# A change to a kernel

A Trainium2 kernel in Tile. Each change is traced through the code before it is run; then its result is given, and at the end why.

## The inputs

From the reference program:

~~~python
kernel_name = 'mk_perceiver_d4_seqx_r4_96a312'
~~~

The reference program's inputs, by name, type and shape:

~~~text
x: float32 [8, 64, 256]
ctx_512: float32 [8, 1601, 128]
L0_xattn_ln1_g: float32 [256]
L0_xattn_ln1_b: float32 [256]
L0_xattn_ln2_g: float32 [256]
L0_xattn_ln2_b: float32 [256]
L0_xattn_a1_wq: float32 [16, 256, 32]
L0_xattn_a1_wk: float32 [16, 256, 32]
L0_xattn_a1_wv: float32 [16, 256, 32]
L0_xattn_a1_li1_w: float32 [512, 256]
L0_xattn_a1_li1_b: float32 [256]
L0_xattn_a1_lnx_g: float32 [256]
L0_xattn_a1_lnx_b: float32 [256]
L0_xattn_a1_lny_g: float32 [256]
L0_xattn_a1_lny_b: float32 [256]
L0_xattn_a1_ln3_g: float32 [256]
L0_xattn_a1_ln3_b: float32 [256]
L0_xattn_a1_li2_w: float32 [256, 1024]
L0_xattn_a1_li2_b: float32 [1024]
L0_xattn_a1_li3_w: float32 [1024, 256]
L0_xattn_a1_li3_b: float32 [256]
L0_xattn_a2_wq: float32 [16, 256, 32]
L0_xattn_a2_wk: float32 [16, 128, 32]
L0_xattn_a2_wv: float32 [16, 128, 32]
L0_xattn_a2_li1_w: float32 [512, 256]
L0_xattn_a2_li1_b: float32 [256]
L0_xattn_a2_lnx_g: float32 [256]
L0_xattn_a2_lnx_b: float32 [256]
L0_xattn_a2_lny_g: float32 [128]
L0_xattn_a2_lny_b: float32 [128]
L0_xattn_a2_ln3_g: float32 [256]
L0_xattn_a2_ln3_b: float32 [256]
L0_xattn_a2_li2_w: float32 [256, 1024]
L0_xattn_a2_li2_b: float32 [1024]
L0_xattn_a2_li3_w: float32 [1024, 256]
L0_xattn_a2_li3_b: float32 [256]
L0_attn_Wqkv: float32 [256, 768]
L0_attn_bqkv: float32 [768]
L0_attn_Wo: float32 [256, 256]
L0_attn_bo: float32 [256]
L0_attn_gamma: float32 [256]
L0_attn_beta: float32 [256]
L0_ffn_Wg: float32 [256, 8]
L0_ffn_W1: float32 [8, 256, 352]
L0_ffn_W2: float32 [8, 256, 352]
L0_ffn_W3: float32 [8, 352, 256]
L0_ffn_Ws1: float32 [256, 704]
L0_ffn_Ws2: float32 [256, 704]
L0_ffn_Ws3: float32 [704, 256]
L1_xattn_Wq: float32 [256, 256]
L1_xattn_bq: float32 [256]
L1_xattn_Wk: float32 [128, 256]
L1_xattn_bk: float32 [256]
L1_xattn_Wv: float32 [128, 256]
L1_xattn_bv: float32 [256]
L1_attn_time_decay: float32 [256]
L1_attn_time_first: float32 [256]
L1_attn_time_mix_k: float32 [256]
L1_attn_time_mix_v: float32 [256]
L1_attn_time_mix_r: float32 [256]
L1_attn_Wk: float32 [256, 256]
L1_attn_Wv: float32 [256, 256]
L1_attn_Wr: float32 [256, 256]
L1_attn_Wo: float32 [256, 256]
L1_ffn_w_router: float32 [256, 8]
L1_ffn_w1: float32 [8, 256, 1024]
L1_ffn_w2: float32 [8, 1024, 256]
L1_ffn_bias: float32 [1, 1, 256]
L2_xattn_Wq: float32 [256, 1024]
L2_xattn_Wk: float32 [128, 1024]
L2_xattn_Wv: float32 [128, 1024]
L2_xattn_Wo: float32 [1024, 256]
L2_xattn_bo: float32 [256]
L2_attn_Wq: float32 [256, 256]
L2_attn_Wk: float32 [256, 256]
L2_attn_Wv: float32 [256, 256]
L2_attn_Wu: float32 [256, 256]
L2_attn_bu: float32 [256]
L2_ffn_gate_w: float32 [8, 256]
L2_ffn_w1: float32 [8, 256, 256]
L2_ffn_b1: float32 [8, 256]
L2_ffn_w2: float32 [8, 256, 256]
L2_ffn_b2: float32 [8, 256]
L2_ffn_w3: float32 [8, 256, 256]
L2_ffn_b3: float32 [8, 256]
L2_ffn_sw1: float32 [256, 256]
L2_ffn_sb1: float32 [256]
L2_ffn_sw2: float32 [256, 256]
L2_ffn_sb2: float32 [256]
L2_ffn_sw3: float32 [256, 256]
L2_ffn_sb3: float32 [256]
L3_xattn_Wq: float32 [256, 256]
L3_xattn_Wkv: float32 [512, 128]
L3_xattn_Wo: float32 [256, 256]
L3_attn_Wq: float32 [256, 256]
L3_attn_bq: float32 [256]
L3_attn_Wk: float32 [256, 256]
L3_attn_bk: float32 [256]
L3_attn_Wv: float32 [256, 256]
L3_attn_bv: float32 [256]
L3_attn_Wd: float32 [256, 256]
L3_attn_bd: float32 [256]
L3_ffn_gate_w: float32 [16, 256]
L3_ffn_w_gate_up: float32 [16, 256, 256]
L3_ffn_w_down: float32 [16, 128, 256]
L3_ffn_shared_w_gate: float32 [704, 256]
L3_ffn_shared_w_up: float32 [704, 256]
L3_ffn_shared_w_down: float32 [256, 704]
L3_ffn_shared_gate_w: float32 [1, 256]
~~~

## The kernel

This version passes the check below. Parts that the changes do not touch are left out, as marked.

~~~python
from contextlib import ExitStack
import numpy as np
import concourse.bacc as bacc
import concourse.bass as bass
import concourse.tile as tile
from concourse import mybir
from concourse._compat import with_exitstack
from concourse.bass_utils import run_bass_kernel_spmd
F32 = mybir.dt.float32
AF = mybir.ActivationFunctionType
ALU = mybir.AluOpType
AX = mybir.AxisListType
PSUM = bass.MemoryType.PSUM
P = 128
B, S, C = 8, 64, 256
NT = B * S
NI = NT // P
H = 16
M, CY = 1601, 128
KT = (M + P - 1) // P
# ... lines 21 to 24 left out
def _rows(w):
    k, n = w.shape
    kc = -(-k // P)
    if kc * P != k:
        w = np.concatenate([w, np.zeros((kc * P - k, n), w.dtype)], 0)
    return np.ascontiguousarray(w.reshape(kc, P, n).transpose(1, 0, 2)).reshape(P, kc * n)
def _heads(w):
    return np.ascontiguousarray(w.transpose(1, 0, 2)).reshape(w.shape[1], -1)
# ... lines 33 to 41 left out
def _v_slots(w, d):
    order = [h for pair in _slot_heads(d) for h in pair]
    return np.ascontiguousarray(w.reshape(*w.shape[:-1], H, d)[..., order, :]).reshape(w.shape)
def _o_slots(w, d):
    pairs = _slot_heads(d)
    per = P // d
    order = [pairs[sh * per + s][hh] for sh in range(len(pairs) // per) for hh in range(2) for s in range(per)]
    return np.ascontiguousarray(w.reshape(H, d, -1)[order]).reshape(w.shape)
def _wk_slots(w, d):
    hpc = P // d
    out = np.zeros((P, H, CY), w.dtype)
    for h in range(H):
        r = (h % hpc) * d
        out[r : r + d, h, :] = w[:, h * d : (h + 1) * d].T
    return out.reshape(P, H * CY)
def _wv_slots(w, d):
    hpc = P // d
    out = np.zeros((CY, H, P), w.dtype)
    for h in range(H):
        r = (h % hpc) * d
        out[:, h, r : r + d] = w[:, h * d : (h + 1) * d]
# ... lines 63 to 68 stand in the diff
    p = np.arange(P)
    parts = {}
    parts["ident"] = np.eye(P)
# ... lines 72 to 77 stand in the diff
    pos = np.arange(S, dtype=np.float32)
    sign = np.where(p % 2 == 0, -1.0, 1.0)[:, None]
    inv = (np.float32(1.0) / np.float32(10000.0) ** (np.arange(0, 16, 2, dtype=np.float32) / np.float32(16))).astype(np.float32)
    ang = (pos[:, None] * inv[None, :]).astype(np.float32).astype(np.float64)
    a0 = ang[:, (p % 16) // 2].T
    a0 = np.concatenate([a0] * 4, 1)
    parts["r0c"], parts["r0s"] = np.cos(a0), np.sin(a0) * sign
    th = (np.float32(1.0) / np.float32(10000.0) ** (np.arange(P, dtype=np.float32) / np.float32(P))).astype(np.float32)
    ang = (pos[:, None] * th[None, :]).astype(np.float32).astype(np.float64)
    a2 = [ang[:, (c * P + p) // 2].T for c in (0, 0, 1, 1)]
    parts["r2c"] = np.concatenate([np.cos(a) for a in a2], 1)
    parts["r2s"] = np.concatenate([np.sin(a) * sign for a in a2], 1)
    at, n = {}, 0
    for k, v in parts.items():
        at[k] = (n, v.shape[1])
        n += v.shape[1]
    return np.ascontiguousarray(np.concatenate([np.asarray(v, np.float32) for v in parts.values()], 1)), at
def _layout(z):
    a = {}
    a["x"] = np.ascontiguousarray(z["x"].reshape(NI, P, C).transpose(1, 0, 2)).reshape(P, NI * C)
    ctx = z["ctx_512"]
    pad = np.concatenate([ctx, np.zeros((B, KT * P - M, CY), ctx.dtype)], 1)
    pad = np.concatenate([pad, np.ones((B, KT * P, 1), ctx.dtype)], 2)
    a["cn"] = np.ascontiguousarray(pad.reshape(B, KT, P, CY + 1).transpose(0, 2, 1, 3)).reshape(B, P, KT * (CY + 1))
    a["ct"] = np.ascontiguousarray(ctx.transpose(0, 2, 1))
    f = "L0_xattn_"
    for s, short in ((f + "a1_", "a1"), (f + "a2_", "a2")):
        a[short + "wq"] = _rows(_heads(z[s + "wq"]))
        if short == "a1":
            a["a1wk"] = _rows(_heads(z[s + "wk"]))
            a["a1wv"] = _rows(_v_slots(_heads(z[s + "wv"]), 32))
        else:
            a["a2wk"] = _wk_slots(_heads(z[s + "wk"]), 32)
            a["a2wv"] = _wv_slots(_heads(z[s + "wv"]), 32)
        a[short + "li1"] = _rows(_o_slots(z[s + "li1_w"], 32) if short == "a1" else z[s + "li1_w"])
        a[short + "li2"] = _rows(z[s + "li2_w"])
        a[short + "li3"] = _rows(z[s + "li3_w"])
    w = z["L0_attn_Wqkv"]
    wq, wk, wv = w[:, :C], w[:, C : 2 * C], w[:, 2 * C :]
    a["b0q"] = np.concatenate([_rows(wq), _rows(_swap(wq))], 1)
    a["b0k"] = np.concatenate([_rows(wk), _rows(_swap(wk))], 1)
    a["b0vo"] = np.concatenate([_rows(_v_slots(wv, 16)), _rows(_o_slots(z["L0_attn_Wo"], 16))], 1)
    f = "L0_ffn_"
    a["f0g"] = _rows(z[f + "Wg"])
    a["f0up"] = np.stack([np.concatenate([_rows(u), _rows(v)], 1) for u, v in zip(z[f + "W1"], z[f + "W2"])])
    a["f0dn"] = np.stack([_rows(u) for u in z[f + "W3"]])
    a["f0s1"], a["f0s2"], a["f0s3"] = _rows(z[f + "Ws1"]), _rows(z[f + "Ws2"]), _rows(z[f + "Ws3"])
    f = "L1_xattn_"
    a["x1q"] = _rows(z[f + "Wq"])
    a["x1kv"] = np.concatenate([_rows(np.ascontiguousarray(z[f + "Wk"].T)), z[f + "Wv"]], 1)
    f = "L1_attn_"
    t = {k: _rows(np.ascontiguousarray(z[f + k].T)) for k in ("Wk", "Wv", "Wr", "Wo")}
    a["r1a"] = np.concatenate([t["Wk"], t["Wv"]], 1)
    a["r1b"] = np.concatenate([t["Wr"], t["Wo"]], 1)
    a["f1g"] = _rows(z["L1_ffn_w_router"])
    a["f1up"] = np.stack([_rows(u) for u in z["L1_ffn_w1"]])
    a["f1dn"] = np.stack([_rows(u) for u in z["L1_ffn_w2"]])
    f = "L2_xattn_"
    a["x2q"] = _rows(z[f + "Wq"])
    a["x2k"] = _wk_slots(z[f + "Wk"], 64)
    a["x2v"] = _wv_slots(z[f + "Wv"], 64)
    a["x2o"] = _rows(z[f + "Wo"])
    f = "L2_attn_"
    wq, wk = (np.ascontiguousarray(z[f + k].T) for k in ("Wq", "Wk"))
    wv, wu = (np.ascontiguousarray(z[f + k].T) for k in ("Wv", "Wu"))
    a["b2q"] = np.concatenate([_rows(wq), _rows(_swap(wq))], 1)
    a["b2k"] = np.concatenate([_rows(wk), _rows(_swap(wk))], 1)
    a["b2vo"] = np.concatenate([_rows(_v_slots(wv, 16)), _rows(_o_slots(wu, 16))], 1)
    f = "L2_ffn_"
    a["f2g"] = _rows(np.ascontiguousarray(z[f + "gate_w"].T))
    a["f2w"] = np.stack([
        np.concatenate([_rows(u), _rows(v), _rows(d)], 1)
        for u, v, d in zip(z[f + "w1"], z[f + "w3"], z[f + "w2"])
    ])
    a["f2s"] = np.concatenate([_rows(z[f + k]) for k in ("sw1", "sw3", "sw2")], 1)
# ... lines 153 to 161 stand in the diff
    a["b3vo"] = np.concatenate([_rows(_v_slots(z[f + "Wv"], 16)), _rows(_o_slots(z[f + "Wd"], 16))], 1)
    f = "L3_ffn_"
    gates = np.concatenate([z[f + "gate_w"], z[f + "shared_gate_w"]], 0)
    a["f3g"] = _rows(np.ascontiguousarray(gates.T))
    a["f3w"] = np.stack([
        np.concatenate([_rows(u), _rows(d)], 1) for u, d in zip(z[f + "w_gate_up"], z[f + "w_down"])
    ])
    for k, s in (("f3s1", "shared_w_gate"), ("f3s2", "shared_w_up"), ("f3s3", "shared_w_down")):
        a[k] = _rows(np.ascontiguousarray(z[f + s].T))
    cols = {}
    for s in ("a1", "a2"):
        for k in ("lnx_g", "lnx_b", "lny_g", "lny_b", "ln3_g", "ln3_b", "li2_b"):
            cols[f"{s}{k}"] = z[f"L0_xattn_{s}_{k}"]
    bq = z["L0_attn_bqkv"]
    cols["b0q"], cols["b0k"] = bq[:C], bq[C : 2 * C]
    cols["b0qs"], cols["b0ks"] = _swap(bq[:C]), _swap(bq[C : 2 * C])
    cols["x1bq"], cols["x1bk"] = z["L1_xattn_bq"], z["L1_xattn_bk"]
    for k in ("time_decay", "time_first", "time_mix_k", "time_mix_v", "time_mix_r"):
        cols[k] = z["L1_attn_" + k]
    cols["f2b1"], cols["f2b3"] = z["L2_ffn_b1"].reshape(-1), z["L2_ffn_b3"].reshape(-1)
# ... lines 182 to 184 left out
    at, n, parts = {}, 0, []
    for k, v in cols.items():
        c = _pcol(v)
        at[k] = (n, c.shape[1])
        n += c.shape[1]
        parts.append(c)
    a["cols"] = np.ascontiguousarray(np.concatenate(parts, 1))
    rows = {
# ... lines 193 to 196 left out
        "f1b": "L1_ffn_bias", "x2o": "L2_xattn_bo", "b2u": "L2_attn_bu", "f2sb2": "L2_ffn_sb2", "b3d": "L3_attn_bd",
    }
    rows = {k: z[v].reshape(C) for k, v in rows.items()}
    rows["b0v"], rows["b3v"] = _v_slots(bq[2 * C :], 16), _v_slots(z["L3_attn_bv"], 16)
    a["rows"] = np.ascontiguousarray(np.stack(list(rows.values())))
    a["const"], cat = _constants()
    return a, at, {k: i for i, k in enumerate(rows)}, cat
@with_exitstack
def perceiver(ctx: ExitStack, tc: tile.TileContext, d, col_at, row_at, const_at, out):
    nc = tc.nc
    keep = ctx.enter_context(tc.tile_pool(name="keep", bufs=1))
    wpool = ctx.enter_context(tc.tile_pool(name="w", bufs=6))
    rpool = ctx.enter_context(tc.tile_pool(name="r", bufs=4))
    nat = ctx.enter_context(tc.tile_pool(name="nat", bufs=3))
    small = ctx.enter_context(tc.tile_pool(name="small", bufs=4))
    tpool = ctx.enter_context(tc.tile_pool(name="t", bufs=2))
    X = keep.tile([P, NI, C], F32, tag="X", name="X")
    nc.sync.dma_start(X.rearrange("p i c -> p (i c)"), d["x"])
    const = keep.tile([P, d["const"].shape[1]], F32, tag="const", name="const")
    nc.sync.dma_start(const, d["const"])
    cols = keep.tile([P, d["cols"].shape[1]], F32, tag="cols", name="cols")
# ... lines 218 to 222 left out
    def K(name):
        n, w = const_at[name]
        return const[:, n : n + w]
    def col(name, c=0):
        n, _ = col_at[name]
        return cols[:, n + c : n + c + 1]
    ident = K("ident")
    def weight(name, e=None):
        src = d[name] if e is None else d[name][e]
        n = src.shape[1]
        assert n <= WSLOT, (name, n)
        t = wpool.tile([P, WSLOT], F32, tag="w", name=f"w_{name}_{e}")
        nc.sync.dma_start(t[:, :n], src)
        return t[:, :n]
    def chunks(w, n):
        return w.rearrange("p (k n) -> p k n", n=n)
# ... lines 239 to 244 left out
    def evac(dst, src):
        turn[0] ^= 1
        if turn[0]:
            nc.scalar.copy(dst, src)
        else:
            nc.vector.tensor_copy(dst, src)
# ... lines 251 to 258 left out
    def normed(src, name="xn"):
        dst = nat.tile([P, NI, C], F32, tag="nat", name=name)
        for i in range(NI):
            normed_tile(dst[:, i, :], src[:, i, :])
        return dst
    def bc_rows(r):
        return r.unsqueeze(1).to_broadcast([P, NI, C])
    def transposed(ps, src, *affines):
        pairs = affines or (None,)
        dsts = [tpool.tile([P, C // P, NT], F32, tag="T", name="T") for _ in pairs]
        for c in range(C // P):
            t = ps.tile([P, 512], F32, tag="ps", name="pst")
            for i in range(NI):
                nc.tensor.transpose(t[:, i * P : (i + 1) * P], src[:, i, c * P : (c + 1) * P], ident)
            for dst, pair in zip(dsts, pairs):
                if pair is None:
                    evac(dst[:, c, :], t)
                else:
                    nc.vector.tensor_scalar(dst[:, c, :], t, col(pair[0], c), col(pair[1], c), ALU.mult, ALU.add)
        return dsts if affines else dsts[0]
    def lin_T(ps, w, src, n, done, size=None):
        kc = src.shape[1]
        for c in range(-(-n // P)):
            m = min(P, n - c * P)
            t = ps.tile([P, 512], F32, tag="ps", name="psl")
            for k in range(kc):
                nc.tensor.matmul(t[:m, :NT], w[:, k, c * P : c * P + m], src[:, k, :], start=k == 0, stop=k == kc - 1)
            done(c, t[:m, :NT])
    def lin_nat(ps, w, srcT, done):
        kc, n = w.shape[1], w.shape[2]
        for i in range(NI):
            t = ps.tile([P, 512], F32, tag="ps", name="psn")
            for k in range(kc):
                nc.tensor.matmul(t[:, :n], srcT[:, k, i * P : (i + 1) * P], w[:, k, :], start=k == 0, stop=k == kc - 1)
            done(i, t[:, :n])
# ... lines 294 to 305 left out
    def self_pools(key):
        return (
            tc.tile_pool(name="ps", bufs=4, space=PSUM), tc.tile_pool(name="psS", bufs=1, space=PSUM),
            tc.tile_pool(name="psO", bufs=1, space=PSUM), tc.tile_pool(name=key, bufs=2),
        )
    def turned_tile(ps, pool, src, *affines):
        t = ps.tile([P, 512], F32, tag="ps", name="pst")
# ... lines 313 to 315 left out
        for n, pair in enumerate(affines or (None,)):
            dst = pool.tile([P, C // P, P], F32, tag=f"xT{n}", name="xT")
# ... lines 318 to 329 left out
    def self_attention(ps, psS, psO, pool, begin, project, wv, wo, dim, done, bv=None, future=False):
# ... lines 331 to 334 left out
        hm = nhp * 2
# ... lines 336 to 345 left out
        def values(i):
            src = st[i]["src"]
            pv = ps.tile([P, 512], F32, tag="ps", name="psv")
            for k in range(src.shape[1]):
                nc.tensor.matmul(pv[:, : H * dim], src[:, k, :], wv[:, k, :], start=k == 0, stop=k == src.shape[1] - 1)
            for b in range(2):
                half = slice(b * S, (b + 1) * S)
                v3 = lambda x: x[half, : H * dim].rearrange("p (j x) -> p j x", x=2 * dim)
                dst = vzs[i % 3][half, :, b, : 2 * dim]
# ... lines 355 to 361 left out
        def score(i):
            qz, kT = st[i]["qz"], st[i]["kT"]
            x = psS.tile([P, 1024], F32, tag="S", name="psS")
            for c in range(nch):
                for hp in range(nhp):
                    for b in range(2):
                        tok = slice(b * S, (b + 1) * S)
                        for g in range(2):
                            rows = slice(g * 64, g * 64 + 64)
                            at = g * 512 + (c * nhp + hp) * P + b * S
                            pair = qz[rows, 2 * c + b, 2 * hp : 2 * hp + 2, :].rearrange("p h s -> p (h s)")
                            nc.tensor.matmul(x[:, at : at + S], pair, kT[rows, c, tok], start=True, stop=True)
            x3 = x.rearrange("p (j s) -> p j s", s=S)
# ... lines 375 to 377 left out
            pr = pool.tile([P, 16, S], F32, tag="pr", name="pr")
# ... lines 379 to 395 left out
            pT = pool.tile([P, 8, P], F32, tag="pT", name="pT")
            for g, eng in ((0, nc.scalar.copy), (1, nc.vector.tensor_copy)):
                t = ps.tile([P, 512], F32, tag="ps", name="psp")
# ... lines 399 to 426 left out
            t = ps.tile([P, 512], F32, tag="ps", name="pso")
# ... lines 428 to 432 left out
            oT = pool.tile([P, nsh * 2, P], F32, tag="oT", name="oT")
# ... lines 434 to 438 left out
        def leave(i):
            oT = st[i]["oT"]
            t = ps.tile([P, 512], F32, tag="ps", name="psn")
            n = nsh * 2
            for k in range(n):
                nc.tensor.matmul(t[:, :C], oT[:, k, :], wo[:, k, :], start=k == 0, stop=k == n - 1)
            done(i, t[:, :C])
            st[i].clear()
        wavefront(begin, enter, score, turn, answer, turn_out, leave)
    def rope_qk(ps, pool, xT, wq, wk, rope, shift=None):
        a = ps.tile([P, 512], F32, tag="ps", name="psq")
        u = ps.tile([P, 512], F32, tag="ps", name="psw")
# ... lines 451 to 464 left out
    def spread(pool, q, hm, nch):
        n = hm.shape[1]
        qz = pool.tile([P, nch * 2, n, S], F32, tag="qz", name="qz")
# ... lines 468 to 475 left out
    HALF = ((0, 7), (7, KT))
    FLASH = {mybir.EngineType.PE, mybir.EngineType.Activation, mybir.EngineType.DVE}
# ... lines 478 to 481 left out
    def load_T(pool, b):
        t = pool.tile([P, M], F32, tag="ct", name="ct")
        nc.sync.dma_start(t, d["ct"][b])
        return t
    def keys(kt):
        return min(P, M - kt * P)
    def flash(ps, psS, psO, pool, tiles):
        units = [(t, n) for t in range(len(tiles)) for n in range(2)]
        st = [dict() for _ in tiles]
        un = [dict() for _ in units]
        later = []
        def scores(u):
            t, n = units[u]
            tl, s = tiles[t], st[t]
            if n == 0:
                s["nm"] = small.tile([P, 4], F32, tag="nm", name="nm", bufs=6)
            nm = s["nm"]
            lo, hi = HALF[n][0] * P, min(M, HALF[n][1] * P)
            x = psS.tile([P, 1024], F32, tag="S", name="psS")
            for at in range(lo, hi, 512):
                to = min(at + 512, hi)
                tl["scores"](at, to, x[:, at - lo : to - lo])
            nc.vector.tensor_reduce(nm[:, n : n + 1], x[:, : hi - lo], AX.X, ALU.max, negate=True)
            if tl.get("shift") is not None:
                nc.vector.tensor_scalar(nm[:, n : n + 1], nm[:, n : n + 1], tl["shift"], tl["shift"], ALU.subtract, ALU.add)
            if n == 1:
                nc.vector.tensor_tensor(nm[:, 2:3], nm[:, 0:1], nm[:, 1:2], ALU.min)
            un[u]["x"] = x
        def weigh(u):
            t, n = units[u]
            nm = st[t]["nm"]
            lo, hi = HALF[n][0] * P, min(M, HALF[n][1] * P)
            pr = pool.tile([P, 7 * P], F32, tag="P", name="P", bufs=3)
            nc.scalar.activation(pr[:, : hi - lo], un[u]["x"][:, : hi - lo], AF.Exp, bias=nm[:, 2 * n : 2 * n + 1])
            if n == 1:
                nc.scalar.activation(nm[:, 3:4], nm[:, 0:1], AF.Exp, bias=nm[:, 2:3], scale=-1.0)
            un[u]["pr"] = pr
        def turned(u):
            t, n = units[u]
            k0, k1 = HALF[n]
            pr = un[u]["pr"]
            pT = pool.tile([P, 7, P], F32, tag="pT", name="pT", bufs=3)
            for g, eng in ((k0, nc.scalar.copy), (k0 + 4, nc.vector.tensor_copy)):
                kts = list(range(g, min(g + 4, k1)))
                x = ps.tile([P, 512], F32, tag="ps", name="psp")
                for j, kt in enumerate(kts):
                    nc.tensor.transpose(x[: keys(kt), j * P : (j + 1) * P], pr[:, (kt - k0) * P : (kt - k0) * P + keys(kt)], ident)
                whole = [kt for kt in kts if keys(kt) == P]
                m = len(whole)
                eng(pT[:, g - k0 : g - k0 + m, :], x[:, : m * P].rearrange("p (j x) -> p j x", x=P))
                if m < len(kts):
                    eng(pT[: keys(kts[-1]), g - k0 + m, :], x[: keys(kts[-1]), m * P : (m + 1) * P])
            un[u]["pT"] = pT
        def summed(u):
            t, n = units[u]
            tl, s = tiles[t], st[t]
            if n == 0:
                s["oa"] = psO.tile([P, 512], F32, tag="oa", name="psav")
            oa = s["oa"]
            tl["av"](oa[:, n * CO : (n + 1) * CO], un[u]["pT"], range(*HALF[n]))
            un[u].clear()
            if n == 0:
                s["u0"] = pool.tile([P, CO], F32, tag="u0", name="u0")
                return
            u0 = s["u0"]
            nc.scalar.activation(u0, oa[:, :CO], AF.Copy, scale=s["nm"][:, 3:4])
            u1 = pool.tile([P, CO + 1], F32, tag="u1", name="u1")
            nc.vector.tensor_tensor(u1[:, :CO], oa[:, CO : 2 * CO], u0, ALU.add)
            nc.vector.reciprocal(u1[:, CO : CO + 1], u1[:, CY : CY + 1])
            more = tl["done"](u1[:, :CY], u1[:, CO : CO + 1])
            if more:
                later.append(more)
        n = len(units)
        with tc.manual_schedule(engines=FLASH):
# ... lines 556 to 558 left out
                    for f in tiles[units[i + 2][0]].get("before", {}).get(units[i + 2][1], ()):
# ... lines 560 to 573 left out
    def flash_pools(key):
        return (
            tc.tile_pool(name="ps", bufs=2, space=PSUM), tc.tile_pool(name="psS", bufs=2, space=PSUM),
            tc.tile_pool(name="psO", bufs=2, space=PSUM), tc.tile_pool(name=key + "f", bufs=2),
        )
    def cross_attention(ps, psS, psO, pool, qT, wk, wv, dim, scale, outT, ln=None):
# ... lines 580 to 583 left out
        cns, cts, qks, oTs, os = {}, {}, {}, {}, {}
        def fetch(b):
            cns[b] = load_nat(pool, b)
            if not ln:
                cts[b] = load_T(pool, b)
# ... lines 589 to 604 left out
        def turn_context(b, g):
            if g == 0:
                cts[b] = pool.tile([P, M], F32, tag="ct", name="ct")
            kts = list(range(g, min(g + 4, KT)))
            t = ps.tile([P, 512], F32, tag="ps", name="psc")
# ... lines 610 to 613 left out
        def ask(b, g):
            if g == 0:
                qks[b] = pool.tile([P, H * S], F32, tag="qk", name="qk")
            t = ps.tile([P, 512], F32, tag="ps", name="psqk")
            for j in range(8):
                h = 8 * g + j
                nc.tensor.matmul(t[:, j * S : (j + 1) * S], wk3[:, h, :], qT[:, h // hpc, b * S : (b + 1) * S], start=True, stop=True)
            nc.scalar.activation(qks[b][:, g * 512 : (g + 1) * 512], t, AF.Copy, scale=scale)
        def answer(b):
            t = ps.tile([P, 512], F32, tag="ps", name="pso")
            for c in range(nch):
                for hh in range(hpc):
                    h = c * hpc + hh
                    nc.tensor.matmul(
                        t[:, c * S : (c + 1) * S], wv3[:, h, :], oTs[b][:, h * S : (h + 1) * S], start=hh == 0, stop=hh == hpc - 1
                    )
            nc.vector.tensor_copy(outT[:, :, b * S : (b + 1) * S], t[:, : nch * S].rearrange("p (c s) -> p c s", s=S))
        def turn_out(b, g):
            if g == 0:
                oTs[b] = pool.tile([P, H * S], F32, tag="oT", name="oT")
            t = ps.tile([P, 512], F32, tag="ps", name="psot")
            for j in range(4):
                nc.tensor.transpose(t[:, j * P : (j + 1) * P], os[b, g][:, j, :], ident)
            dst = oTs[b][:, g * 512 : (g + 1) * 512]
            if ln:
                nc.scalar.activation(dst, t, AF.Identity, bias=col(ln[1]), scale=col(ln[0]))
            else:
                nc.scalar.copy(dst, t)
        def tile_of(b, j):
            g = j // 4
            def scores(lo, hi, t):
                nc.tensor.matmul(t, qks[b][:, j * P : (j + 1) * P], cts[b][:, lo:hi], start=True, stop=True)
            def av(t, pT, kts):
                for kt in kts:
                    n = keys(kt)
                    nc.tensor.matmul(t, pT[:n, kt - kts[0], :], cns[b][:n, kt, :], start=kt == kts[0], stop=kt == kts[-1])
# ... lines 650 to 658 left out
            before = {0: [], 1: []}
            if b + 1 < B:
                at = {(0, 1): [lambda: fetch(b + 1)], (6, 0): [lambda: ask(b + 1, 0)], (6, 1): [lambda: ask(b + 1, 1)]}
                if ln:
                    at[1, 1] = [lambda: center(b + 1)]
                    at[2, 1] = [lambda: square(b + 1)]
                    for g4 in range(4):
                        at[4 + g4 // 2, g4 % 2] = [lambda g4=g4: turn_context(b + 1, 4 * g4)]
                for n in range(2):
                    before[n] = at.get((j, n), [])
            return dict(scores=scores, av=av, done=done, before=before)
        fetch(0)
        if ln:
            center(0)
            square(0)
            for g4 in range(4):
                turn_context(0, 4 * g4)
# ... lines 676 to 681 stand in the diff
        for i in range(NI):
            for k in range(C // P):
                nc.tensor.matmul(t[:, i * n : (i + 1) * n], srcT[:, k, i * P : (i + 1) * P], w[:, k, :], start=k == 0, stop=k == C // P - 1)
        lg = pool.tile([P, NI, n], F32, tag="lg", name="lg")
        nc.vector.tensor_copy(lg, t[:, : NI * n].rearrange("p (i n) -> p i n", n=n))
        return lg
    def wide_e(x, e):
        return x.unsqueeze(2).to_broadcast([P, NI, e])
    def softmax_e(pool, lg, e):
        sc = pool.tile([P, NI, e], F32, tag="sc", name="sc")
        m = pool.tile([P, NI], F32, tag="gm", name="gm")
        nc.vector.tensor_reduce(m, lg, AX.X, ALU.max)
        nc.vector.tensor_tensor(sc, lg, wide_e(m, e), ALU.subtract)
        nc.scalar.activation(sc, sc, AF.Exp)
        s = pool.tile([P, NI], F32, tag="gs", name="gs")
        nc.vector.tensor_reduce(s, sc, AX.X, ALU.add)
        r = pool.tile([P, NI], F32, tag="gr", name="gr")
        nc.vector.reciprocal(r, s)
        nc.vector.tensor_tensor(sc, sc, wide_e(r, e), ALU.mult)
        return sc
    def top2(pool, sc, e):
        ei = K("eiota")[:, :e].unsqueeze(1).to_broadcast([P, NI, e])
        hots, vals = [], []
        left = sc
        for n in range(2):
            m = pool.tile([P, NI], F32, tag=f"m{n}", name=f"m{n}")
            nc.vector.tensor_reduce(m, left, AX.X, ALU.max)
# ... lines 709 to 712 left out
            nc.vector.tensor_reduce(ix, eq, AX.X, ALU.min)
# ... lines 714 to 717 left out
            if n == 0:
                left = pool.tile([P, NI, e], F32, tag="left", name="left")
                nc.vector.scalar_tensor_tensor(left, hot, -3.0e38, sc, ALU.mult, ALU.add)
        return hots, vals
    def gated(ps, pool, srcT, wg, wu, wd, n, done, bg=None, bu=None):
        nh = -(-n // P)
        hT = pool.tile([P, nh, NT], F32, tag=f"hT{nh}", name="hT")
        kc = C // P
        for c in range(nh):
            m = min(P, n - c * P)
            tg = ps.tile([P, 512], F32, tag="ps", name="psg")
            tu = ps.tile([P, 512], F32, tag="ps", name="psu")
# ... lines 730 to 732 left out
            sg = pool.tile([P, NT], F32, tag="sg", name="sg")
# ... lines 734 to 736 left out
            else:
                nc.scalar.activation(sg[:m], tg[:m], AF.Silu, bias=bg(c))
                nc.vector.scalar_tensor_tensor(hT[:m, c, :], tu[:m], bu(c), sg[:m], ALU.add, ALU.mult)
        for i in range(NI):
            t = ps.tile([P, 512], F32, tag="ps", name="psd")
# ... lines 742 to 745 left out
    def into_X(i, t):
# ... lines 747 to 751 left out
    def add_row_to_X(name):
        nc.vector.tensor_tensor(X, X, bc_rows(row(name)), ALU.add)
    def general(n=8):
        return tc.tile_pool(name="ps", bufs=n, space=PSUM)
# ... lines 756 to 763 left out
    with tc.tile_pool(name="l0res", bufs=1) as res:
# ... lines 765 to 767 left out
        wq, wk, wv = (chunks(weight("a1" + k), 512) for k in ("wq", "wk", "wv"))
        li1 = chunks(weight("a1li1"), C)
        g1, b1, r1 = row("ln1_g"), row("ln1_b"), row("a1li1_b")
        ps, psS, psO, pool = self_pools("a1")
        with ps as ps, psS as psS, psO as psO, pool as pool:
# ... lines 773 to 782 left out
            def project(i):
                xT, yT = turned_tile(ps, pool, xns[i], ("a1lnx_g", "a1lnx_b"), ("a1lny_g", "a1lny_b"))
                q = ps.tile([P, 512], F32, tag="ps", name="psq")
                proj_tile(q, wq, xT, 4)
                k = ps.tile([P, 512], F32, tag="ps", name="psk")
                proj_tile(k, wk, yT, 4)
                qz = spread(pool, q.rearrange("p (c s) -> p c s", s=P), K("hm32"), 4)
                kT = pool.tile([P, 4, P], F32, tag="kT", name="kT")
# ... lines 791 to 795 left out
        with general() as ps, tc.tile_pool(name="m1", bufs=1) as mp:
# ... lines 797 to 801 left out
        with tc.tile_pool(name="a2o", bufs=1) as op:
            oT = op.tile([P, 4, NT], F32, tag="oT", name="oT2")
            with tc.tile_pool(name="a2", bufs=1) as pool:
                wq, wk, wv, li1 = (weight("a2" + k) for k in ("wq", "wk", "wv", "li1"))
                qT = pool.tile([P, 4, NT], F32, tag="qT", name="qT")
# ... lines 807 to 809 left out
                ps, psS, psO, fp = flash_pools("a2")
                with ps as ps, psS as psS, psO as psO, fp as fp:
                    cross_attention(ps, psS, psO, fp, qT, wk, wv, 32, 32 ** -0.5, oT, ln=("a2lny_g", "a2lny_b"))
            with general() as ps, tc.tile_pool(name="m2", bufs=1) as mp:
# ... lines 814 to 818 left out
    def small_attention(key, wq, wk, wvo, begin, xn, done, rope=None, bq=None, bk=None, bv=None):
        ps, psS, psO, pool = self_pools(key)
        with ps as ps, psS as psS, psO as psO, pool as pool:
# ... lines 822 to 824 left out
            for n, b in enumerate((bq, bk) if bq else ()):
                for c in range(2):
                    dst = shift[:, 2 * n + c, :]
# ... lines 828 to 838 left out
                    t = ps.tile([P, 512], F32, tag="ps", name="psq")
# ... lines 840 to 845 left out
    wq, wk, wvo = (chunks(weight(k), C) for k in ("b0q", "b0k", "b0vo"))
# ... lines 847 to 871 left out
    with general() as ps, tc.tile_pool(name="f0", bufs=2) as pool:
        wg = chunks(weight("f0g"), 8)
        xT = transposed(ps, normed(X))
# ... lines 875 to 879 left out
        r = pool.tile([P, NI], F32, tag="pr", name="pr")
# ... lines 881 to 891 left out
    with tc.tile_pool(name="x1", bufs=1) as pool:
        wq = chunks(weight("x1q"), C)
        wkv = weight("x1kv")
        wk, wv = chunks(wkv[:, : 2 * CY], CY), wkv[:, 2 * CY :]
        qT = pool.tile([P, 2, NT], F32, tag="qT", name="qT")
        qk = pool.tile([P, NT], F32, tag="qk", name="qk")
        qb = pool.tile([P, NI], F32, tag="qb", name="qb")
        oT = pool.tile([P, NT], F32, tag="oT", name="oT")
        with general() as ps:
            xT = transposed(ps, normed(X))
            lin_T(ps, wq, xT, C, lambda c, t: nc.scalar.activation(qT[:, c, :], t, AF.Identity, bias=col("x1bq", c)))
            lin_T(ps, wk, qT, CY, lambda c, t: evac(qk, t))
            t = ps.tile([P, 512], F32, tag="ps", name="psb")
# ... lines 905 to 908 left out
        ps, psS, psO, fp = flash_pools("x1")
        with ps as ps, psS as psS, psO as psO, fp as fp:
            ctx_of = {}
            def fetch(i):
                for j in range(2):
                    cn = fp.tile([P, KT, CO], F32, tag="cn", name="cn", bufs=4)
                    nc.sync.dma_start(cn.rearrange("p k c -> p (k c)"), d["cn"][2 * i + j])
                    ct = fp.tile([P, M], F32, tag="ct", name="ct", bufs=4)
                    nc.sync.dma_start(ct, d["ct"][2 * i + j])
                    ctx_of[2 * i + j] = cn, ct
            def tile_of(i):
                def scores(lo, hi, t):
                    for j in range(2):
                        at = (2 * i + j) * S
                        nc.tensor.matmul(t[j * S : (j + 1) * S], qk[:, at : at + S], ctx_of[2 * i + j][1][:, lo:hi], start=True, stop=True)
# ... lines 924 to 935 left out
                        t = ps.tile([P, 512], F32, tag="ps", name="psot")
# ... lines 937 to 945 left out
    with general() as ps, tc.tile_pool(name="r1", bufs=1) as pool:
        NC_ = C // P
        wkv, wro = chunks(weight("r1a"), C), chunks(weight("r1b"), C)
        xT = transposed(ps, normed(X))
# ... lines 950 to 958 left out
        for n, (k, w, dst) in enumerate((("k", wkv[:, 0:2], kk), ("v", wkv[:, 2:4], vv), ("r", wro[:, 0:2], rr))):
# ... lines 960 to 971 left out
        n0, _ = col_at["time_decay"]
# ... lines 973 to 982 left out
        for j in range(6):
            s = 1 << j
            old, new = pp[j % 2], pp[1 - j % 2]
            lo, hi = (lambda x: g3(x)[:, :, : S - s]), (lambda x: g3(x)[:, :, s:])
# ... lines 987 to 1001 left out
        lo, hi = (lambda x: g3(x)[:, :, : S - 1]), (lambda x: g3(x)[:, :, 1:])
# ... lines 1003 to 1020 left out
    with general() as ps, tc.tile_pool(name="f1", bufs=2) as pool:
# ... lines 1022 to 1024 left out
        xT = transposed(ps, xn)
        sc = softmax_e(pool, logits(ps, pool, wg, xT), 8)
        hots, _ = top2(pool, sc, 8)
        sel = pool.tile([P, NI, 8], F32, tag="sel", name="sel")
# ... lines 1029 to 1031 left out
        t = ps.tile([P, 512], F32, tag="ps", name="pspos")
        for i in range(NI):
            for j in range(i + 1):
                nc.tensor.matmul(t[:, i * 8 : (i + 1) * 8], K("tri") if j == i else ones, sel[:, j, :], start=j == 0, stop=j == i)
        pos = pool.tile([P, NI, 8], F32, tag="pos", name="pos")
        nc.vector.scalar_tensor_tensor(pos, t[:, : NI * 8].rearrange("p (i e) -> p i e", e=8), 1.0, sel, ALU.add, ALU.mult)
        nc.vector.tensor_scalar(pos, pos, -1.0, None, ALU.add)
        put = pool.tile([P, NI, 8, CAP], F32, tag="put", name="put", bufs=1)
        get = pool.tile([P, NI, 8, P], F32, tag="get", name="get", bufs=1)
        for i in range(NI):
            for g in range(2):
                t = ps.tile([P, 512], F32, tag="ps", name="psget")
                for j in range(4):
                    e = 4 * g + j
                    nc.vector.tensor_scalar(put[:, i, e, :], K("iota"), pos[:, i, e : e + 1], None, ALU.is_equal)
                    dw = pool.tile([P, CAP], F32, tag="dw", name="dw", bufs=4)
                    nc.gpsimd.tensor_scalar(dw, put[:, i, e, :], w[:, i, e : e + 1], 1.0, ALU.mult, ALU.mult)
                    nc.tensor.transpose(t[:, j * P : (j + 1) * P], dw, ident)
                evac(get[:, i, 4 * g : 4 * g + 4, :], t.rearrange("p (j x) -> p j x", x=P))
        xb = pool.tile([P, C // P, 8, CAP], F32, tag="xb", name="xb", bufs=1)
        for c in range(C // P):
            for g in range(2):
                t = ps.tile([P, 512], F32, tag="ps", name="psxb")
# ... lines 1055 to 1059 left out
                evac(xb[:, c, 4 * g : 4 * g + 4, :], t.rearrange("p (e s) -> p e s", s=CAP))
        ye = pool.tile([P, 8, C], F32, tag="ye", name="ye", bufs=1)
        for e in range(8):
            up, dn = chunks(weight("f1up", e), 1024), chunks(weight("f1dn", e), C)
            hT = pool.tile([P, 8, CAP], F32, tag="hT", name="hT")
            for g in range(2):
                t = ps.tile([P, 512], F32, tag="ps", name="psh")
# ... lines 1067 to 1071 left out
            t = ps.tile([P, 512], F32, tag="ps", name="psy")
            for f in range(8):
                nc.tensor.matmul(t[:, :C], hT[:, f, :], dn[:, f, :], start=f == 0, stop=f == 7)
            evac(ye[:, e, :], t[:, :C])
        add_row_to_X("f1b")
        for i in range(NI):
            t = ps.tile([P, 512], F32, tag="ps", name="psc")
            for e in range(8):
                nc.tensor.matmul(t[:, :C], get[:, i, e, :], ye[:, e, :], start=e == 0, stop=e == 7)
            into_X(i, t[:, :C])
    def plain_cross(key, dim, scale):
        nch = H * dim // P
        with tc.tile_pool(name=key, bufs=1) as pool:
            wq, wk, wv, wo = (weight(key + k) for k in "qkvo")
            qT = pool.tile([P, nch, NT], F32, tag="qT", name="qT")
            oT = pool.tile([P, nch, NT], F32, tag="oTall", name="oTall")
            with general() as ps:
                xT = transposed(ps, normed(X))
                lin_T(ps, chunks(wq, H * dim), xT, H * dim, lambda c, t: evac(qT[:, c, :], t))
            ps, psS, psO, fp = flash_pools(key)
# ... lines 1092 to 1099 stand in the diff
    attend_into_X("b2", (wq[:, 0:2], wq[:, 2:4]), (wk[:, 0:2], wk[:, 2:4]), wvo, "b2u", rope=(K("r2c"), K("r2s")))
    with general() as ps, tc.tile_pool(name="f2", bufs=2) as pool:
        wg = chunks(weight("f2g"), 8)
        b2 = pool.tile([8, C], F32, tag="b2", name="b2", bufs=1)
        nc.sync.dma_start(b2, d["f2b"])
        xT = transposed(ps, normed(X))
        sc = softmax_e(pool, logits(ps, pool, wg, xT), 8)
        hots, _ = top2(pool, sc, 8)
        w = pool.tile([P, NI, 8], F32, tag="wt", name="wt")
        nc.vector.tensor_tensor(w, hots[0], hots[1], ALU.add)
        nc.vector.tensor_tensor(w, w, sc, ALU.mult)
        t = ps.tile([P, 512], F32, tag="ps", name="pswt")
        for i in range(NI):
            nc.tensor.transpose(t[:8, i * P : (i + 1) * P], w[:, i, :], ident)
        wT = pool.tile([8, NT], F32, tag="wT", name="wT", bufs=1)
        nc.vector.tensor_copy(wT, t[:8])
        add_row_to_X("f2sb2")
        for i in range(NI):
            t = ps.tile([P, 512], F32, tag="ps", name="psb2")
            nc.tensor.matmul(t[:, :C], wT[:, i * P : (i + 1) * P], b2, start=True, stop=True)
            into_X(i, t[:, :C])
        for e in range(-1, 8):
            ww = chunks(weight("f2s") if e < 0 else weight("f2w", e), C)
            b1, b3, n = ("f2sb1", "f2sb3", 0) if e < 0 else ("f2b1", "f2b3", 2 * e)
            gated(
                ps, pool, xT, ww[:, 0:2], ww[:, 2:4], ww[:, 4:6], C,
# ... lines 1126 to 1132 stand in the diff
        wg = chunks(weight("f3g"), 17)
        xT = transposed(ps, normed(X))
        lg = logits(ps, pool, wg, xT)
        gate = pool.tile([P, NI], F32, tag="gate", name="gate")
        nc.scalar.activation(gate, lg[:, :, 16], AF.Sigmoid)
        sc = softmax_e(pool, lg[:, :, :16], 16)
        hots, (m1, m2) = top2(pool, sc, 16)
        r = pool.tile([P, NI], F32, tag="pr", name="pr")
        nc.vector.tensor_tensor(r, m1, m2, ALU.add)
        nc.vector.reciprocal(r, r)
        w = pool.tile([P, NI, 16], F32, tag="wt", name="wt")
        nc.vector.tensor_tensor(w, hots[0], hots[1], ALU.add)
        nc.vector.tensor_tensor(w, w, sc, ALU.mult)
        nc.vector.tensor_tensor(w, w, wide_e(r, 16), ALU.mult)
        gated(
            ps, pool, xT, chunks(weight("f3s1"), 704), chunks(weight("f3s2"), 704), chunks(weight("f3s3"), C), 704,
            into_X_by(lambda i: gate[:, i : i + 1]),
        )
        for e in range(16):
            ww = weight("f3w", e)
            gu = chunks(ww[:, : 2 * C], C)
            gated(
                ps, pool, xT, gu[:, :, :P], gu[:, :, P:], chunks(ww[:, 2 * C :], C), P,
                into_X_by(lambda i: w[:, i, e : e + 1]),
            )
    for i in range(NI):
        nc.sync.dma_start(out[i * P : (i + 1) * P, :], X[:, i, :])
def kernel(**inputs):
# ... lines 1161 to 1163 left out
    for name, a in arrays.items():
        a = np.ascontiguousarray(a)
        named[f"in_{name}_dram"] = a
        aps[name] = nc.dram_tensor(f"in_{name}_dram", a.shape, mybir.dt.from_np(a.dtype), kind="ExternalInput").ap()
    out = nc.dram_tensor("out_0_dram", (NT, C), F32, kind="ExternalOutput").ap()
# ... lines 1169 to 1171 left out
    return r.results[0]["out_0_dram"].reshape(B, S, C)
~~~

## The check

Each version is built for the chip and then run in the instruction-level simulator with its race detector on. The run must end, and the outputs must be finite and agree with the reference within bounds. A version can fail by a data race, a semaphore race, a deadlock, NaN or inf, wrong values, a read of memory that it has not written, or a refusal by the build. The simulator fills memory that was never written with NaN and refuses most reads of bytes that still belong to an earlier tile. Tile gives a tile its slot at its first write; tiles of one tag take their slots in the order in which the code first writes them, while other ready work may be reordered; a deadlock over slots is found when the kernel is built.

## Change 1, to the kernel above

~~~diff
--- before.py
+++ after.py
@@ -63,6 +63,8 @@
     return out.reshape(CY, H * P)
 def _swap(w):
     return np.ascontiguousarray(w.reshape(*w.shape[:-1], -1, 2)[..., ::-1]).reshape(w.shape)
+def _halves_swapped(w):
+    return np.ascontiguousarray(w.reshape(*w.shape[:-1], -1, 2, P // 2)[..., ::-1, :]).reshape(w.shape)
 def _pcol(v):
     return np.ascontiguousarray(v.reshape(-1, P).T)
 def _constants():
@@ -72,6 +74,11 @@
     parts["tri"] = (p[:, None] < p[None, :]).astype(np.float64)
     parts["hm16"] = (p[:, None] % 64 // 16 == np.arange(4)[None, :]) * 0.25
     parts["hm32"] = (p[:, None] % 64 // 32 == np.arange(2)[None, :]) * 32 ** -0.5
+    sel = np.zeros((P, 2, P))
+    for n in range(2):
+        sel[4 * n + p // 32, n, p] = 1.0
+    parts["sel32"] = sel.reshape(P, 2 * P)
+    parts["own16"] = (p[:, None] // 16 % 2 == p[None, :] // S).astype(np.float64)
     parts["future"] = (np.arange(S)[None, :] > (p % S)[:, None]).astype(np.float64)
     parts["iota"] = np.broadcast_to(p.astype(np.float64), (P, P))
     parts["eiota"] = np.broadcast_to(np.arange(16) - BIG, (P, 16))
@@ -153,9 +160,9 @@
     a["f2b"] = z[f + "b2"]
     f = "L3_xattn_"
     wkv = np.ascontiguousarray(z[f + "Wkv"].T)
-    a["x3q"] = _rows(np.ascontiguousarray(z[f + "Wq"].T))
-    a["x3k"] = _wk_slots(wkv[:, :C], 16)
-    a["x3v"] = _wv_slots(wkv[:, C:], 16)
+    wq = np.ascontiguousarray(z[f + "Wq"].T)
+    a["x3q"] = _rows(np.concatenate([wq, _halves_swapped(wq)], 1))
+    a["x3kv"] = np.concatenate([wkv[:, :C], _halves_swapped(wkv[:, :C]), wkv[:, C:]], 1)
     a["x3o"] = _rows(np.ascontiguousarray(z[f + "Wo"].T))
     f = "L3_attn_"
     a["b3qk"] = np.concatenate([_rows(z[f + "Wq"]), _rows(z[f + "Wk"])], 1)
@@ -676,6 +683,168 @@
         ask(0, 0)
         ask(0, 1)
         flash(ps, psS, psO, pool, [tile_of(b, j) for b in range(B) for j in range(NTL)])
+    CUT = ((0, 448, 896), (896, 1249, M))
+    def narrow_attention(ps, psS, psO, pool, q, wkv, outT):
+        hm = K("hm16")
+        cts, qzs, kTs, vs, quads = {}, {}, {}, {}, {}
+        units = [(b, c, n, j) for b in range(B) for c in range(2) for n in range(2) for j in range(4)]
+        un = [dict() for _ in units]
+        flip = [0]
+        def out_of(dst, src):
+            flip[0] ^= 1
+            (nc.scalar.copy if flip[0] else nc.vector.tensor_copy)(dst, src)
+        def fetch(b):
+            if b < B:
+                cts[b] = load_T(pool, b)
+        def ask(b):
+            qzs[b] = qz = pool.tile([P, 4, 4, S], F32, tag="qz", name="qz")
+            for m in range(4):
+                nc.gpsimd.tensor_scalar(qz[:, :, m, :], q[:, :, b * S : (b + 1) * S], hm[:, m : m + 1], None, ALU.mult)
+        def key_part(b, c, n, h):
+            if (n, h) == (0, 0):
+                kTs[b, c] = pool.tile([P, M], F32, tag="kT", name="kT", bufs=3)
+            lo, hi = CUT[n][h : h + 2]
+            t = ps.tile([P, 512], F32, tag="ps", name="psk")
+            nc.tensor.matmul(t[:, : hi - lo], wkv[:, h * C + c * P : h * C + (c + 1) * P], cts[b][:, lo:hi], start=True, stop=True)
+            out_of(kTs[b, c][:, lo:hi], t[:, : hi - lo])
+        def value_part(b, k):
+            if k == 0:
+                vs[b] = pool.tile([P, KT, C], F32, tag="v", name="v")
+            t = ps.tile([P, 512], F32, tag="ps", name="psv")
+            kts = range(k, min(k + 2, KT))
+            for kt in kts:
+                at = (kt - k) * C
+                n = keys(kt)
+                nc.tensor.matmul(t[:n, at : at + C], cts[b][:, kt * P : kt * P + n], wkv[:, 2 * C : 3 * C], start=True, stop=True)
+            n = keys(kts[-1])
+            m = len(kts)
+            out_of(vs[b][:n, k : k + m, :], t[:n, : m * C].rearrange("p (k c) -> p k c", c=C))
+        prep = [lambda b, c=c, n=n, h=h: key_part(b, c, n, h) for c in range(2) for n in range(2) for h in range(2)]
+        prep += [lambda b, k=k: value_part(b, k) for k in range(0, KT, 2)]
+        def scores(u):
+            b, c, n, j = units[u]
+            if n == 0 and j == 0:
+                quads[b, c] = dict(
+                    nm=small.tile([P, 3, 4], F32, tag="nm3", name="nm3"), sums=small.tile([P, 2, 4], F32, tag="sums", name="sums")
+                )
+            nm = quads[b, c]["nm"]
+            x = psS.tile([P, 2, 512], F32, tag="S", name="psS")
+            w = CUT[n][1] - CUT[n][0]
+            if n == 1:
+                nc.vector.memset(x[:, 1, w - 1 : w], -3.0e38)
+            for h in range(2):
+                lo, hi = CUT[n][h : h + 2]
+                rows = slice(64 * ((j // 2) ^ h), 64 * ((j // 2) ^ h) + 64)
+                pair = qzs[b][rows, 2 * h + c, 2 * (j % 2) : 2 * (j % 2) + 2, :].rearrange("p h s -> p (h s)")
+                nc.tensor.matmul(x[:, h, : hi - lo], pair, kTs[b, c][rows, lo:hi], start=True, stop=True)
+            nc.vector.tensor_reduce(nm[:, n, j : j + 1], x[:, :, :w], AX.XY, ALU.max, negate=True)
+            if n == 1:
+                nc.vector.tensor_tensor(nm[:, 2, j : j + 1], nm[:, 0, j : j + 1], nm[:, 1, j : j + 1], ALU.min)
+            un[u]["x"] = x
+        def weigh(u):
+            b, c, n, j = units[u]
+            qd = quads[b, c]
+            w = CUT[n][1] - CUT[n][0]
+            pr = pool.tile([P, 7 * P], F32, tag="P", name="P", bufs=3)
+            nc.scalar.activation(
+                pr[:, : 2 * w].rearrange("p (h x) -> p h x", h=2), un[u]["x"][:, :, :w], AF.Exp,
+                bias=qd["nm"][:, 2 * n, j : j + 1], accum_out=qd["sums"][:, n, j : j + 1],
+            )
+            un[u]["pr"] = pr
+        def turned(u):
+            b, c, n, j = units[u]
+            k0, k1 = HALF[n]
+            pr = un[u]["pr"]
+            if j == 0:
+                quads[b, c]["pT", n] = pool.tile([P, 4, 7, P], F32, tag="pT4", name="pT4")
+            pT = quads[b, c]["pT", n]
+            for g, eng in ((k0, nc.scalar.copy), (k0 + 4, nc.vector.tensor_copy)):
+                kts = list(range(g, min(g + 4, k1)))
+                x = ps.tile([P, 512], F32, tag="ps", name="psp")
+                for i, kt in enumerate(kts):
+                    nc.tensor.transpose(x[: keys(kt), i * P : (i + 1) * P], pr[:, (kt - k0) * P : (kt - k0) * P + keys(kt)], ident)
+                whole = [kt for kt in kts if keys(kt) == P]
+                m = len(whole)
+                eng(pT[:, j, g - k0 : g - k0 + m, :], x[:, : m * P].rearrange("p (j x) -> p j x", x=P))
+                if m < len(kts):
+                    eng(pT[: keys(kts[-1]), j, g - k0 + m, :], x[: keys(kts[-1]), m * P : (m + 1) * P])
+            un[u].clear()
+        def summed(u):
+            b, c, n, j = units[u]
+            if j < 3:
+                return []
+            qd = quads[b, c]
+            if n == 0:
+                qd["oa"] = psO.tile([P, 512], F32, tag="oa", name="psav")
+            oa, pT = qd["oa"], qd["pT", n]
+            kts = range(*HALF[n])
+            for kt in kts:
+                m = keys(kt)
+                for g in range(4):
+                    nc.tensor.matmul(
+                        oa[32 * g : 32 * g + 32, n * P : (n + 1) * P], vs[b][:m, kt, c * P + 32 * g : c * P + 32 * g + 32],
+                        pT[:m, g, kt - kts[0], :], start=kt == kts[0], stop=kt == kts[-1],
+                    )
+            if n == 0:
+                return []
+            nm, sums = qd["nm"], qd["sums"]
+            w = small.tile([P, 12], F32, tag="w12", name="w12")
+            def weights():
+                nc.gpsimd.tensor_tensor(w[:, 8:12], nm[:, 2, :], nm[:, 0, :], ALU.subtract)
+                nc.scalar.activation(w[:, 8:12], w[:, 8:12], AF.Exp)
+                nc.gpsimd.tensor_tensor(w[:, 0:4], sums[:, 0, :], w[:, 8:12], ALU.mult)
+                nc.gpsimd.tensor_tensor(w[:, 0:4], w[:, 0:4], sums[:, 1, :], ALU.add)
+            def shares():
+                nc.vector.reciprocal(w[:, 4:8], w[:, 0:4])
+                nc.gpsimd.tensor_tensor(w[:, 0:4], w[:, 4:8], w[:, 8:12], ALU.mult)
+            def across():
+                t = ps.tile([P, 512], F32, tag="ps", name="psw")
+                nc.tensor.transpose(t[:8, :P], w[:, 0:8], ident)
+                wT = pool.tile([8, P], F32, tag="wT", name="wT")
+                nc.scalar.copy(wT, t[:8, :P])
+                qd["wT"] = wT
+            def over_channels():
+                t = ps.tile([P, 512], F32, tag="ps", name="pswb")
+                for i in range(2):
+                    nc.tensor.matmul(t[:, i * P : (i + 1) * P], K("sel32")[:8, i * P : (i + 1) * P], qd["wT"], start=True, stop=True)
+                wb = pool.tile([P, 2 * P], F32, tag="wb", name="wb")
+                nc.scalar.copy(wb, t[:, : 2 * P])
+                qd["wb"] = wb
+            def leave():
+                r = pool.tile([P, 2 * P], F32, tag="res", name="res")
+                nc.vector.tensor_tensor(r, oa[:, : 2 * P], qd["wb"], ALU.mult)
+                nc.gpsimd.tensor_tensor(r[:, :P], r[:, :P], r[:, P:], ALU.add)
+                nc.gpsimd.tensor_tensor(r[:, :P], r[:, :P], K("own16"), ALU.mult)
+                nc.gpsimd.tensor_tensor(outT[:, c, b * S : (b + 1) * S], r[:, :S], r[:, S:P], ALU.add)
+            return [weights, shares, across, over_channels, leave]
+        fetch(0)
+        fetch(1)
+        ask(0)
+        n = len(units)
+        later = {}
+        with tc.manual_schedule(engines=FLASH):
+            for f in prep:
+                f(0)
+            for i in range(-2, n + 6):
+                if 0 <= i + 2 < n:
+                    scores(i + 2)
+                if 0 <= i < n:
+                    turned(i)
+                if 0 <= i + 2 < n:
+                    weigh(i + 2)
+                if 0 <= i < n:
+                    b, k = i // 16, i % 16
+                    if k == 0:
+                        fetch(b + 2)
+                        if b + 1 < B:
+                            ask(b + 1)
+                    elif b + 1 < B:
+                        prep[k - 1](b + 1)
+                if 0 <= i - 1 < n:
+                    for at, f in enumerate(summed(i - 1)):
+                        later[i + 1 + at] = f
+                if i in later:
+                    later.pop(i)()
     def logits(ps, pool, w, srcT):
         n = w.shape[2]
         t = ps.tile([P, 512], F32, tag="ps", name="psg")
@@ -1092,8 +1261,7 @@
             with ps as ps, psS as psS, psO as psO, fp as fp:
                 cross_attention(ps, psS, psO, fp, qT, wk, wv, dim, scale, oT)
             with general() as ps:
-                if key == "x2":
-                    add_row_to_X("x2o")
+                add_row_to_X(key + "o")
                 lin_nat(ps, chunks(wo, C), oT, into_X)
     plain_cross("x2", 64, 64 ** -0.5)
     wq, wk, wvo = (chunks(weight(k), C) for k in ("b2q", "b2k", "b2vo"))
@@ -1126,7 +1294,18 @@
                 into_X if e < 0 else into_X_by(lambda i: w[:, i, e : e + 1]),
                 bg=lambda c: col(b1, n + c), bu=lambda c: col(b3, n + c),
             )
-    plain_cross("x3", 16, 0.25)
+    with tc.tile_pool(name="x3", bufs=1) as pool:
+        wq, wkv, wo = (weight("x3" + k) for k in ("q", "kv", "o"))
+        qT = pool.tile([P, 4, NT], F32, tag="qT", name="qT")
+        oT = pool.tile([P, 2, NT], F32, tag="oTall", name="oTall")
+        with general() as ps:
+            xT = transposed(ps, normed(X))
+            lin_T(ps, chunks(wq, 2 * C), xT, 2 * C, lambda c, t: evac(qT[:, c, :], t))
+        ps, psS, psO, fp = flash_pools("x3")
+        with ps as ps, psS as psS, psO as psO, fp as fp:
+            narrow_attention(ps, psS, psO, fp, qT, wkv, oT)
+        with general() as ps:
+            lin_nat(ps, chunks(wo, C), oT, into_X)
     wqk, wvo = chunks(weight("b3qk"), C), chunks(weight("b3vo"), C)
     attend_into_X("b3", wqk[:, 0:2], wqk[:, 2:4], wvo, "b3d", bq="b3bq", bk="b3bk", bv="b3v")
     with general() as ps, tc.tile_pool(name="f3", bufs=2) as pool:
~~~

### Trace

1. Hunks in order.
- `_halves_swapped`: host helper that swaps the 64-column halves of each 128 columns.
- `_constants`: adds `sel32` (256 columns) and `own16` (128) to `const`.
- `_layout`: `x3q` becomes [128, 2·512]; `x3kv` [128, 768] replaces `x3k` and `x3v`.
- `narrow_attention`: new SBUF tags `qz`, `kT` (bufs 3), `v`, `pT4`, `wT`, `wb`, `res`; `nm3`, `sums`, `w12` in `small`; reused `ct`, `P`; PSUM tags `ps` (2 banks), `S` (2×2), `oa` (2).
- `plain_cross`: `add_row_to_X(key + "o")`.
- Call site: `plain_cross("x3", ...)` becomes an `x3` pool with `qT` [P,4,512] and `oT` [P,2,512].

2. Host names. Do any readers of `x3k`/`x3v` survive? The only reader was `plain_cross("x3")`, which is removed. `plain_cross` is then called only with "x2", so `key + "o"` is "x2o", a name in `rows`. `wq` is rebound in `_layout`, but the later L3 lines read `z[f + "Wq"]`. Closed.

3. Do query and key halves pair up? `lin_T` writes chunks 0,1 from `wq` and 2,3 from the swapped copy. `scores` takes `2 * h + c` with rows `64 * ((j // 2) ^ h)`. For j=0, h=0: rows 0–63, chunk c, slots 0,1: heads 0,1. For h=1: rows 64–127 of the swapped chunk, which hold original rows 0–63: heads 0,1 again. For j=3, h=1: rows 0–63 of the swapped chunk are original 64–127, slots 2,3: heads 6,7. Keys use `wkv[:, h * C + c * P ...]`, so range h is stored in the same swapped form. `hm16` gives the mask and 0.25. Agreed.

4. Cut arithmetic. n=0: 448+448=896, w=448. n=1: 1249−896=353 and 1601−1249=352, w=353. The spare column `x[:, 1, 352:353]` gets −3.0e38. `pr[:, :706]` places key 896+x at x; the pad is index 705. `turned` reads at most (12−7)·128+65=705 elements, so the pad is never turned. Its exponential is 0, so `accum_out` is unaffected.

5. Does the matmul erase the memset? The memset precedes the matmul with `start=True` into columns 0–351 of the same bank. The Trainium skill's PSUM page says that flag clears bits, not data, over the bank, and that bytes the matmul does not write stay readable by VectorE. The two engines touch one bank, and Tile serialises a same-bank pair. The −3.0e38 survives. The memset dtype is F32, legal in PSUM.

6. Row tiles and banks. h=0 and h=1 use opposite 64-row tiles; do they share a bank? The tile is [P, 2, 512] F32, so h picks a 2 KiB bank of its own. Closed by `x[:, h, : hi - lo]`. All banks: 2 + 4 + 2 = 8.

7. Column tiles. `oa[32 * g : 32 * g + 32, ...]` starts at partitions 0, 32, 64, 96 with M=32; the tensor-engine page of the Trainium skill names those starts as legal. The four open groups lie in different quadrants, so each `start` clears only its own. The n=1 start falls after n=0 ends at kt=6, on columns 128–255; the n=0 data remain. The last kt uses m=65 rows of `vs` and `pT`, exactly the rows written.

8. Merge weights. `nm[:, 0]` = −max0, `nm[:, 2]` = −max overall. `w[:, 8:12]` = exp(max0 − max). Total = sums0·f + sums1. Columns 0:4 become f/total, 4:8 1/total. After the transpose, row 4n+j; `sel32` row 4n+p//32 spreads it to the 32 channels of pair g=p//32. `own16` keeps columns of head parity p//16%2, and adding `r[:, :S]` and `r[:, S:P]` gives natural channel order, which `x3o` expects. `sums` has no memset: it relies on `accum_out` overwriting. The Trainium skill says the accumulator output is the sum along the free dimension; it does not state that an old destination is added.

9. Slots over the loop, by hand.
- `prep` has 8+7=15 entries and k=1..15 runs all.
- i=0: `fetch(2)` replaces `ct[0]`, whose last readers were the upfront `f(0)` calls.
- `ask(1)` at i=0 takes the second `qz`; `ask(2)` at i=16 needs `qz[0]`, last read by `scores(15)` at i=13.
- `kT[1,0]` at i=1 is the third slot. `kT[1,1]` at i=5 needs `kT[0,0]`, last read by unit 7. `scores(i + 2)` = `scores(7)` stands earlier in the same trip. Exactly enough.
- `v[2]` at i=25 needs `v[0]`, last read by `summed(15)` at i=16.
- `pT4` group 2 at i=8 needs group 0, read by `summed(3)` at i=4.
- `P`: `weigh(i+2)` comes third after i and i+1; slot reuse needs `turned(i-1)`, already written.
No first write waits on a later instruction.

10. Tail. The last unit is 127; `summed(127)` at i=128 stores steps at 129..133; the range ends at n+5=133, so `leave` runs. Groups come 8 trips apart and use 5, so no `later` key is overwritten. `oa` of group G is read 5 trips after its n=1 half; the slot is wanted again only at group G+2. `nm3` has two live out of four.

11. Operands. GpSimd touches `nm`, `sums`, `w`, `r`, `qz`, `q`, `outT` and the `hm16` and `own16` slices of `const`: all SBUF. The `leave` multiply has one PSUM input (`oa`) and one SBUF input. Each `ps` tile is evacuated right after its matmuls, so two buffers cannot close a cycle. The `[P,2,w]` max with `AX.XY` gives [P,1], matching `nm[:, n, j : j + 1]`.

12. Space, in bytes per partition with 32-byte padding. Flash pool: qz 8192, ct 12864, kT 19296, v 26624, P 10752, pT4 28672, wT 1024, wb 2048, res 2048: 111520. `x3`: 8192+4096=12288. `nat` 12288, `t` 8192, `X` 4096. `const` has 1878 columns: 7520. The weight slots need at least 2048 columns (`a2wk`), 6·8192=49152 or more. Together 205056. `rpool`, `cols` and `small` are partly in left-out lines; four 1 KiB rows, about 400 of `cols` and two to two and a half KiB of `small` make roughly 212000 against about 208 KiB. The value of `WSLOT` is left out too, so the total cannot be closed; with 2048 columns it appears to fit narrowly.

13. Weighing. Indexing, slots, bank use and the merge all close. The riskiest new access is the memset column beside a `start=True` matmul, closed by the rule that only bits are cleared; the tightest reuse is `kT[b+1, 1]`, closed by `scores(i + 2)` preceding `prep[k - 1](b + 1)`. What remains is a build refusal for lack of SBUF, possible but not shown by the printed lines. The forecast is a pass.

Verdict before the run: it passes the check (chance of passing: 73 in 100).

### Result

The version passed the check. It also gave the right result on a Trainium2 chip.

## Why change 1 passed

A near version read memory that it had not written, or went out of bounds:

~~~text
RuntimeError: Attempt to read data for sbuf tensor pT4_13593 (id: 1681) accessed memory that's uninitialized
~~~

From that version to this one:

~~~diff
--- before.py
+++ after.py
@@ -757,6 +757,6 @@
             pr = un[u]["pr"]
             if j == 0:
-                quads[b, c]["pT"] = pool.tile([P, 4, 7, P], F32, tag="pT4", name="pT4")
-            pT = quads[b, c]["pT"]
+                quads[b, c]["pT", n] = pool.tile([P, 4, 7, P], F32, tag="pT4", name="pT4")
+            pT = quads[b, c]["pT", n]
             for g, eng in ((k0, nc.scalar.copy), (k0 + 4, nc.vector.tensor_copy)):
                 kts = list(range(g, min(g + 4, k1)))
@@ -777,5 +777,5 @@
             if n == 0:
                 qd["oa"] = psO.tile([P, 512], F32, tag="oa", name="psav")
-            oa, pT = qd["oa"], qd["pT"]
+            oa, pT = qd["oa"], qd["pT", n]
             kts = range(*HALF[n])
             for kt in kts:
~~~

The easiest place to break is the handover between key halves. In each trip `turned(i)` is traced before `summed(i - 1)`. At i=4, unit 4 is (0, 0, 1, 0), so `turned(4)` creates the n=1 `pT4` tile before `summed(3)` multiplies the n=0 tile. The line `quads[b, c]["pT", n] = pool.tile(...)` keeps both handles, and `oa, pT = qd["oa"], qd["pT", n]` picks the older one.

In the near version both halves shared the key `"pT"`. `summed(3)` therefore got the n=1 tile, in which only j=0 had been written. Its matmuls take g = 0 to 3, and g=1 to 3 of that tile had not been written yet. This fits the message about a `pT4` tile that is "uninitialized"; the first bad read is likely g=1 at kt=0, since the message names no instruction.

Two slots suffice: the third `pT4` tile, at i=8, reuses the one last read by `summed(3)` at i=4. The deciding rule comes from the code: the dictionary key is looked up when `summed` is called, one trip after the last `turned` of its half. The message supplies the rule that in the simulator these matmuls may not read unwritten memory.

The trace in hindsight. Step 9 came nearest: "`pT4` group 2 at i=8 needs group 0, read by `summed(3)` at i=4" is right about slots, but does not mention that the n=1 tile is already created at i=4, before that read. It never asked which tile the dictionary key returns when `turned(4)` precedes `summed(3)`, so the near version's fault was not closed.

Step 8 closed the `sums` accumulator on a missing statement; the correct results in the simulator and on the chip settle that for this kernel. Step 12 rested on left-out lines (`WSLOT`, `rpool`, `cols`); its 111520 and 205056 recount correctly, and the pass settles that the kernel fits. The memset of step 5 rests on the PSUM rule quoted there; both runs agree with it.

To carry over. When a software-pipelined loop traces the next group's producer before the previous group's consumer, check that the handle in the dictionary still names the consumer's tile, besides counting its slots.
